# A change to a kernel

A Trainium2 kernel in raw Bass. Each change is traced through the code before it is run; then its result is given, and at the end why.

## The inputs

From the reference program:

~~~python
kernel_name = 'mk_flamingo_gated_d1_seqx_r4_59f8c8'
~~~

The reference program's inputs, by name, type and shape:

~~~text
x: float32 [16, 112, 512]
ctx_1024: float32 [16, 375, 256]
g_xattn: float32 [1]
g_ffn: float32 [1]
L0_xattn_Wq: float32 [512, 512]
L0_xattn_bq: float32 [512]
L0_xattn_Wk: float32 [256, 512]
L0_xattn_bk: float32 [512]
L0_xattn_Wv: float32 [256, 512]
L0_xattn_bv: float32 [512]
L0_xattn_Wkv_dca: float32 [256, 1024]
L0_xattn_bkv_dca: float32 [1024]
L0_xattn_qn_w: float32 [32]
L0_xattn_qn_b: float32 [32]
L0_xattn_kn_w: float32 [32]
L0_xattn_kn_b: float32 [32]
L0_xattn_kn_dca_w: float32 [32]
L0_xattn_kn_dca_b: float32 [32]
L0_xattn_Wo: float32 [512, 512]
L0_xattn_bo: float32 [512]
L0_ffn_Wg: float32 [2, 512]
L0_ffn_W0a: float32 [1024, 512]
L0_ffn_b0a: float32 [1024]
L0_ffn_W0b: float32 [512, 1024]
L0_ffn_b0b: float32 [512]
L0_ffn_W1a: float32 [1024, 512]
L0_ffn_b1a: float32 [1024]
L0_ffn_W1b: float32 [512, 1024]
L0_ffn_b1b: float32 [512]
~~~

## The kernel

This version passes the check below. Parts that the changes do not touch are left out, as marked.

~~~python
from contextlib import ExitStack
import concourse.bass as bass
from concourse import mybir
F32 = mybir.dt.float32
F32R = mybir.dt.float32r
F16 = mybir.dt.float16
ALU = mybir.AluOpType
ACT = mybir.ActivationFunctionType
AX = mybir.AxisListType
P = 128
B, T, C = 16, 112, 512
S, CK, DCA = 375, 256, 16
H, HD = 16, 32
M = S - DCA
# ... lines 15 to 17 left out
KC, KK, KF = C // P, CK // P, F // P
ROWS = [P, P, M - 2 * P]
KEYS = [P, P, S - 2 * P]
G = 4
# ... lines 22 to 41 stand in the diff
    def before(self, use):
        bank = self.bank(use)
        return self.base[bank] + sum(self.bank(u) == bank for u in self.uses[:self.uses.index(use)])
    def after(self):
        return [self.base[k] + sum(self.bank(u) == k for u in self.uses) for k in range(BANKS)]
def at_least(eng, sem, value):
    if not (isinstance(value, int) and value <= 0):
# ... lines 49 to 57 stand in the diff
    with eng.Fori(0, PAIRS) as i:
        if chain:
# ... lines 60 to 75 stand in the diff
    def enter(self, i):
        self.before, self.n, self.base = self.n, 0, i * self.per_turn + self.n
    def leave(self, turns):
        assert self.n == self.per_turn, f"{self.n} own results a turn"
        self.n, self.base = self.before + turns * self.per_turn, 0
    def link(self, ins):
        ins.then_inc(self.sem, 1)
        self.n += 1
        self.eng.wait_ge(self.sem, self.base + self.n)
def one(n, size):
    return slice(n * size, (n + 1) * size) if isinstance(n, int) else bass.ds(n * size, size)
def transfers(n, par, more):
    return n * 8 + (16 * more - 8 * par)
def heads(ap):
    return ap.rearrange("p (h d) -> p h d", d=HD)
def build(nc, a, out):
    x1_dram = nc.dram_tensor("x1_scratch", (B * T, C + 2), F32, kind="Internal").ap()
    vd_dram = nc.dram_tensor("vd_scratch", (B * DCA, H * VW), F32, kind="Internal").ap()
    with ExitStack() as whole:
# ... lines 95 to 101 left out
        with ExitStack() as attention:
# ... lines 103 to 106 left out
            rows = {n: asb(f"row_{n}", [P, C]) for n in ("bq", "bk", "bv", "bo")}
            norms = {n: asb(f"row_{n}", [P, HD]) for n in ("qn_w", "qn_b", "kn_w", "kn_b")}
            kdT = asb("kdT", [P, H, B * DCA], F16)
# ... lines 110 to 112 left out
def prepare(nc, a, w, rows, norms, kdT, vd_dram, gates, identf, identh):
    with ExitStack() as ctx:
# ... lines 115 to 150 left out
        with nc.Block() as block:
            @block.sync
            def _(sp):
                def load(name, dst, src):
                    sp.dma_start(dst, src).then_inc(loaded[name], 16)
# ... lines 156 to 179 left out
                sp.wait_ge(vd_used, ND)
                sp.dma_start(vd_dram.rearrange("(t p) v -> p t v", p=P),
                             vd[:, :, :, :].rearrange("p t h v -> p t (h v)")).then_inc(vd_stored, 16)
                sp.wait_ge(vd_stored, 16)
            @block.gpsimd
            def _(pool):
                nc.gpsimd.memset(identf[:, :], 0.0).then_inc(idents, 1)
                pool.wait_ge(idents, 1)
                nc.gpsimd.affine_select(out=identf[:, :], in_=identf[:, :], compare_op=ALU.not_equal, fill=1.0,
                                        base=0, pattern=[[-1, P]], channel_multiplier=1).then_inc(idents, 1)
# ... lines 190 to 220 left out
                link(nc.vector.tensor_scalar(rows["bo"][:, :], rows["bo"][:, :], gates[:, 0:1], None, ALU.mult))
# ... lines 222 to 253 left out
            def _(act):
                def hi(n):
                    name = order[n]
                    if name in ("wkd", "wk", "wq"):
                        act.wait_ge(centered, 1 + ("wkd", "wk", "wq").index(name))
# ... lines 259 to 300 left out
def attend(nc, a, w, rows, norms, kdT, vd_dram, gates, identf, identh, x1_dram):
    with ExitStack() as ctx:
# ... lines 303 to 308 left out
        x_raw = [sb(f"x_raw{i}", [T, C]) for i in range(2)]
        xb = [sb(f"xb{i}", [T, C]) for i in range(2)]
        y_raw = [sb(f"y_raw{i}", [P, KK, S]) for i in range(2)]
        y_hi, y_lo = sb("y_hi", [P, KK, S], F32R), sb("y_lo", [P, KK, S], F32R)
        xn = sb("xn", [T, C])
        x_hi, x_lo = sb("x_hi", [P, KC, T], F32R), sb("x_lo", [P, KC, T], F32R)
# ... lines 315 to 319 left out
        kT = [sb(f"kT{i}", [P, H, S + 1], F16) for i in range(2)]
        qT = [sb(f"qT{i}", [P, H, T], F16) for i in range(2)]
# ... lines 322 to 328 left out
        cm, cd = sb("cm", [T, G, HD]), sb("cd", [T, G, HD])
        ctxn = sb("ctxn", [T, H, HD])
        c_hi, c_lo = sb("c_hi", [P, KC, T], F32R), sb("c_lo", [P, KC, T], F32R)
# ... lines 332 to 336 left out
        w_ready = [sem(f"work_ready{i}") for i in range(BANKS)]
        w_free = [sem(f"work_free{i}") for i in range(BANKS)]
        x_in, y_in, vd_in, x1_out = ([sem(f"{n}{i}") for i in range(2)] for n in ("x_in", "y_in", "vd_in", "x1_out"))
        consts = sem("consts_ready")
        own_v, own_a, own_p = sem("vector_own2"), sem("scalar_own2"), sem("pool_own2")
# ... lines 342 to 346 left out
        def wait_free(pe, st, use):
            at_least(pe, w_free[st.bank(use)], st.before(use))
        def wait_ready(eng, st, use):
# ... lines 350 to 355 stand in the diff
            link(nv.tensor_tensor(out_, guess, guess, ALU.mult))
            link(nv.tensor_tensor(out_, out_, v, ALU.mult))
            link(nv.tensor_scalar(out_, out_, -0.5, 1.5, ALU.mult, ALU.add))
            link(nv.tensor_tensor(out_, out_, guess, ALU.mult))
        with nc.Block() as block:
            @block.sync
            def _(sp):
                def load(n, par):
                    at_least(sp, s["x_normed"], n - 1)
                    at_least(sp, s["xb_ready"], n - 1)
                    sp.dma_start(x_raw[par][:, :], a["x"].rearrange("b t c -> (b t) c")[one(n, T), :])\
                        .then_inc(x_in[par], 16)
                    at_least(sp, s["y_lo_ready"], n - 1)
                    sp.dma_start(y_raw[par][:, :, :], a["ctxT"].rearrange("b (k p) m -> p (b k) m", p=P)
                                 [:, one(n, KK), :]).then_inc(y_in[par], 16)
                def dca_values(n, par):
                    at_least(sp, s["pv_ready"], NG * (n - 1))
                    sp.dma_start(v_last[par][ROWS[2]:KEYS[2], :, :],
                                 vd_dram[one(n, DCA), :].rearrange("k (h v) -> k h v", h=H)).then_inc(vd_in[par], 16)
                def store(n, par):
                    sp.wait_ge(s["x1_ready"], n + 1)
                    sp.dma_start(x1_dram[one(n, T), :], x1[par][:, :]).then_inc(x1_out[par], 16)
                for par in range(2):
                    sp.sem_inc(x1_out[par], 1)
                sp.wait_ge(consts, 1)
# ... lines 381 to 393 stand in the diff
            @block.vector
            def _(dve):
                chain = Chain(dve, own_v, VECTOR_OWN)
# ... lines 397 to 403 left out
                for i in range(2):
                    link(nv.memset(v_main[i][:, :, :, HD + 1:], 0.0))
                    link(nv.memset(v_main[i][:, :, :, HD:HD + 1], 1.0))
                    link(nv.memset(v_last[i][:, :, HD + 1:], 0.0))
                    last = nv.memset(v_last[i][:, :, HD:HD + 1], 1.0)
# ... lines 409 to 444 stand in the diff
                    dve.wait_ge(s["high_ready"], n + 1)
                    nv.tensor_copy(stack[0:m, :, second:second + HD], stack[0:m, :, 0:HD])\
                        .then_inc(s["copied_ready"], 1)
                def maxima(b, g, lo, up):
                    for h in range(lo, up):
                        n = b * H + (G * g + h)
                        dve.wait_ge(s["top_ready"], n + 1)
                        nv.tensor_reduce(nmax[:, h, 0:1], top[h % 2][0:T, 0:M], AX.X, ALU.max, negate=True)
                        nv.tensor_reduce(nmax[:, h, 1:2], top[h % 2][0:T, M:S], AX.X, ALU.max, negate=True)\
                            .then_inc(s["top_free"], 1)
                def shifts(b, g):
                    dve.wait_ge(s["top_free"], b * H + G * (g + 1))
                    hs = shift[:, G * g:G * g + G, :]
                    link(nv.tensor_scalar(hs[:, :, 0:2], nmax[:, :, :], 1.0 / UNIT, None, ALU.mult))
                    nv.scalar_tensor_tensor(out=hs[:, :, 2:4], in0=nmax[:, :, :], scalar=1.0 / UNIT,
                                            in1=hs[:, :, 0:2], op0=ALU.mult, op1=ALU.subtract)\
                        .then_inc(s["shift_ready"], 1)
                def context(st, use, g):
# ... lines 463 to 474 left out
                def key_copy(st, tile):
                    k = int(tile[2])
                    wait_ready(dve, st, tile)
                    nv.tensor_copy(kT[1 - st.parity][:, 8:16, k * P:k * P + ROWS[k]], halves(tile, st, ROWS[k]))\
                        .then_inc(w_free[st.bank(tile)], 1)
                def low_rows(st, use, lo, hi, hi_sem, value):
                    wait_ready(dve, st, use)
                    dve.wait_ge(hi_sem, value)
                    nv.tensor_tensor(lo[:, :, :].rearrange("p k t -> p (k t)"), work[st.bank(use)][:, 0:KC * T],
                                     hi[:, :, :].rearrange("p k t -> p (k t)"), ALU.subtract)\
# ... lines 485 to 509 stand in the diff
                        nv.scalar_tensor_tensor(out=x1[npar][:, 0:C], in0=work[st.bank("Wo")][0:T, :],
                                                scalar=gates[0:T, 0:1], in1=xb[npar][:, :],
                                                op0=ALU.mult, op1=ALU.add).then_inc(w_free[st.bank("Wo")], 1)
                        dve.wait_ge(w_free[st.bank("Wo")], st.before("Wo") + 1)
                        link(nv.bn_stats(bn[:, :], x1[npar][:, 0:C]))
# ... lines 515 to 555 stand in the diff
                chain = Chain(act, own_a, SCALAR_OWN)
# ... lines 557 to 569 stand in the diff
                def row_guess(n):
                    act.wait_ge(s["x_var"], n + 1)
                    link(ns.activation(xln[:, :], xve[:, :], ACT.Ln))
                    ns.activation(xy[:, :], xln[:, :], ACT.Exp, scale=-0.5).then_inc(s["x_rsqrt"], 1)
                def context_high(n, par):
                    act.wait_ge(y_in[par], transfers(n, par, 1))
                    ns.activation(y_hi[:, :, :], y_raw[par][:, :, :], ACT.Copy).then_inc(s["y_hi_ready"], 1)
                def copy_pv(b, g):
                    act.wait_ge(s["pv_ready"], b * NG + (g + 1))
# ... lines 579 to 588 stand in the diff
                    at_least(act, s["pv_ready"], b * NG + (g - 1))
                    for k in range(3):
                        n = b * (3 * NG) + (3 * g + k)
                        act.wait_ge(s["score_ready"], n + 1)
                        ns.activation(p[g % 2][k][0:KEYS[k], :], score[(3 * g + k) % 2][0:KEYS[k], 0:G * T],
                                      ACT.Exp, scale=SCALE).then_inc(s["exp_ready"], 1)
                def values(st, tile):
                    k, par = int(tile[1]), 1 - st.parity
                    wait_ready(act, st, tile)
                    dst = v_last[par][0:ROWS[2], :, 0:HD] if k == 2 else v_main[par][:, k, :, 0:HD]
                    ns.activation(dst, heads(work[st.bank(tile)][0:ROWS[k], :]), ACT.Copy)\
                        .then_inc(w_free[st.bank(tile)], 1)
                def key_copy(st, tile):
                    k = int(tile[2])
                    wait_ready(act, st, tile)
                    ns.activation(kT[1 - st.parity][:, 0:8, k * P:k * P + ROWS[k]], halves(tile, st, ROWS[k]),
                                  ACT.Copy).then_inc(w_free[st.bank(tile)], 1)
                def query_copy(st, j):
                    use = f"qt{j}"
                    wait_ready(act, st, use)
                    ns.activation(qT[1 - st.parity][:, 8 * j:8 * j + 8, :], halves(use, st, T), ACT.Copy)\
                        .then_inc(w_free[st.bank(use)], 1)
                def high_rows(st, use, hi, done):
                    wait_ready(act, st, use)
# ... lines 613 to 673 stand in the diff
                    link(ng.tensor_tensor(heads(ka[0:m, :]), heads(kn[0:m, :]),
                                          norms[kind + "_w"][0:m, :].unsqueeze(1).to_broadcast([m, H, HD]), ALU.mult))
# ... lines 676 to 682 stand in the diff
                                     stacks[tile][0:m, :, 0:HD], ALU.subtract).then_inc(s["low_ready"], 1)
                    pool.wait_ge(s["low_ready"], n + 1)
                def context_low(n, par):
                    pool.wait_ge(s["y_hi_ready"], n + 1)
# ... lines 687 to 710 stand in the diff
                nt = nc.tensor
                def three(dst, m, left, right, depth, cols):
                    parts = [(k, i, j) for k in range(depth) for i, j in ((0, 0), (0, 1), (1, 0))]
                    for n, (k, i, j) in enumerate(parts):
# ... lines 715 to 717 left out
                def turn_rows(st, use, src):
                    wait_free(pe, st, use)
                    for k in range(KC):
                        last = nt.transpose(work[st.bank(use)][:, k * T:(k + 1) * T], src[:, k * P:(k + 1) * P],
                                            identf[0:T, 0:T])
                    last.then_inc(w_ready[st.bank(use)], 1)
                def project(st, tile):
                    k = int(tile[1])
# ... lines 726 to 733 stand in the diff
                    dst = halves(use, st, m)
                    for h in range(8):
                        last = nt.transpose(dst[:, h, :], stacks[tile][0:m, 8 * j + h, :], identh[0:m, 0:m])
                    last.then_inc(w_ready[st.bank(use)], 1)
                def tops(b, par, g, lo, up):
                    for h in range(lo, up):
                        n = b * H + (G * g + h)
# ... lines 741 to 757 stand in the diff
                            last = nt.matmul(score[(3 * g + k) % 2][0:KEYS[k], h * T:(h + 1) * T],
                                             kT[st.parity][:, G * g + h, k * P:k * P + KEYS[k]],
                                             qT[st.parity][:, G * g + h, :], start=True, stop=True)
                        last.then_inc(s["score_ready"], 1)
                def weigh(st, g):
                    pe.wait_ge(s["exp_ready"], st.b * (3 * NG) + 3 * (g + 1))
                    at_least(pe, s["ctx_copied"], st.b * NG + g)
                    if g == 0:
                        pe.wait_ge(vd_in[st.parity], transfers(st.b, st.parity, 1))
# ... lines 767 to 774 left out
                def turn_context(st, use, b, g):
                    pe.wait_ge(s["ctx_copied"], b * NG + (g + 1))
                    wait_free(pe, st, use)
                    for h in range(G):
                        last = nt.transpose(work[st.bank(use)][0:T, h * VW:(h + 1) * VW],
# ... lines 780 to 859 stand in the diff
    TURNS = B // G // 2
    SLOTS = 4
    NQ = 2 * KF
    with ExitStack() as ctx:
# ... lines 864 to 902 left out
        with nc.Block() as block:
            @block.sync
            def _(sp):
                sp.dma_start(stats[:, :, :], x1_dram.rearrange("(b t) c -> t b c", t=T)[:, :, C:C + 2])\
                    .then_inc(s["stats_in"], 16)
                for par in range(2):
                    sp.sem_inc(s[f"out_done{par}"], 1)
                for e in range(2):
                    sp.dma_start(up_b[:, e, :], a[f"b{e}a"]).then_inc(s["rows_in"], 16)
                sp.dma_start(b0[:, :], a["b0b"].unsqueeze(0).to_broadcast([T, C])).then_inc(s["rows_in"], 16)
                sp.dma_start(b1[:, :], a["b1b"].unsqueeze(0).to_broadcast([T, C])).then_inc(s["rows_in"], 16)
                sp.dma_start(wg[:, :], a["Wg"][0:1, :].to_broadcast([T, C])).then_inc(s["rows_in"], 16)
                sp.dma_start(junk[:, :], a["Wg"][1:2, :].to_broadcast([T, C])).then_inc(s["rows_in"], 16)
                for n, (e, kind, k) in enumerate(chunks):
                    if n >= 2:
                        sp.wait_ge(s["w_lo_ready"], n - 1)
# ... lines 919 to 921 left out
                    sp.dma_start(dst, src).then_inc(s[f"w_in{n % 2}"], 16)
                with sp.Fori(0, TURNS) as i:
                    for par in range(2):
                        sp.wait_ge(s[f"out_done{par}"], i * (16 * G) + 1)
                        sp.dma_start(x1[par][:, :, :], x1_dram.rearrange("(b t) c -> t b c", t=T)
                                     [:, bass.ds(i * (2 * G) + par * G, G), :]).then_inc(s[f"x1_in{par}"], 16)
                    for par in range(2):
                        for t in range(G):
                            sp.wait_ge(s["final"], i * (2 * G) + (par * G + t + 1 + CREDIT["final"]))
# ... lines 931 to 933 left out
                for par in range(2):
                    sp.wait_ge(s[f"out_done{par}"], TURNS * 16 * G + 1)
            @block.vector
            def _(dve):
# ... lines 938 to 942 left out
                def prelude(i, par):
# ... lines 944 to 958 left out
                    for t in range(G):
                        dve.wait_ge(s["biased"], i * (2 * G) + (par * G + t + 1))
                        nv.scalar_tensor_tensor(out=x1[par][:, t, 0:C], in0=b0[:, :],
                                                scalar=scale[par][:, 0, t:t + 1], in1=x1[par][:, t, 0:C],
                                                op0=ALU.mult, op1=ALU.add).then_inc(s["based"], 1)
# ... lines 964 to 968 left out
                nv.tensor_scalar(rs_ve[:, :], stats[:, :, 1], EPS_ROW, None, ALU.add).then_inc(s["rs_var"], 1)
# ... lines 970 to 1024 left out
            def _(act):
                ns = nc.scalar
# ... lines 1027 to 1052 left out
            def _(pe):
                nt = nc.tensor
                pe.sem_inc(s["down_ready"], CREDIT["down_ready"])
                def up(i, par, q):
# ... lines 1057 to 1061 left out
                    parts = [(k, x, y) for k in range(KC) for x, y in ((0, 0), (0, 1), (1, 0))]
# ... lines 1063 to 1124 left out
~~~

## The check

Each version is built for the chip and then run in the instruction-level simulator with its race detector on. The run must end, and the outputs must be finite and agree with the reference within bounds. A version can fail by a data race, a semaphore race, a deadlock, NaN or inf, wrong values, a read of memory that it has not written, or a refusal by the build. The simulator fills memory that was never written with NaN and refuses most reads of bytes that still belong to an earlier tile. The race detector takes semaphore waits and drains, with what follows from them, as order. Queue order serves between TensorE's matmuls and transposes, except in the row-tile case below; on another engine it does not order a compute instruction's write after an earlier compute instruction's read, whatever the distance. It also counts as data races, when nothing orders them, two engines on one PSUM bank and 32-partition quadrant, reads included; two matmuls from different row tiles of one tiling mode into one bank and quadrant; and two Pool instructions in which different Q7 cores both read or both write the same 16 partitions, the cores being counted from each operand's start partition. A wait on an engine's compute instruction covers its earlier compute instructions. Most reads of SBUF or PSUM bytes last written under another tensor's name are refused, padding included.

## Change 1, to the kernel above

~~~diff
--- before.py
+++ after.py
@@ -22,20 +22,22 @@
 NG = H // G
 UNIT = 64.0
 VW = 66
-USES = ["mt0", "ct3", "xT", "K0", "V0", "cT", "Wo",
-        "mt1", "ct0", "Q", "K1", "V1",
-        "mt2", "ct1", "kt00", "kt01", "qt0", "qt1", "K2", "V2",
-        "mt3", "ct2", "kt10", "kt11", "kt20", "kt21"]
-OF_C = {"mt0", "mt1", "mt2", "mt3", "ct0", "ct1", "ct2"}
+USES = ["ct3", "V0", "V1", "cT", "K2", "V2", "kt00", "kt01", "mt1",
+        "ct0", "qt0", "qt1", "xT", "Wo", "kt10", "kt11", "K0", "mt2",
+        "ct1", "Q", "kt20", "kt21", "mt3",
+        "ct2", "K1", "mt0"]
+OF_C = {"mt1", "mt2", "mt3", "ct0", "ct1", "ct2"}
 OF_D = {"ct3", "cT", "Wo"}
+OF_E = {"xT", "K0", "Q", "K1"}
 BANKS = 3
 VECTOR_OWN, SCALAR_OWN, POOL_OWN = 86, 10, 8
 CHAIN = ["K0", "Q", "K1", "K2"]
 class Step:
-    def __init__(self, b, parity, a, c, d, base, pre=True):
-        self.b, self.parity, self.a, self.c, self.d, self.base = b, parity, a, c, d, base
-        self.pre = a and pre
-        self.uses = [u for u in USES if (c if u in OF_C else d if u in OF_D else a)]
+    def __init__(self, b, parity, parts, base):
+        self.b, self.parity, self.base = b, parity, base
+        self.a, self.c, self.d, self.e = (x in parts for x in "acde")
+        self.uses = [u for u in USES if (self.c if u in OF_C else self.d if u in OF_D else
+                                         self.e if u in OF_E else self.a)]
     @staticmethod
     def bank(use):
         return USES.index(use) % BANKS
@@ -49,9 +51,11 @@
         eng.wait_ge(sem, value)
 PAIRS = (B - 4) // 2
 def run_steps(eng, body, chain=None):
-    st = Step(-1, 1, True, False, False, [0] * BANKS)
+    st = Step(-2, 0, "e", [0] * BANKS)
     body(st)
-    st = Step(0, 0, True, True, False, st.after())
+    st = Step(-1, 1, "ae", st.after())
+    body(st)
+    st = Step(0, 0, "ace", st.after())
     body(st)
     per = [sum(Step.bank(u) == k for u in USES) for k in range(BANKS)]
     start = st.after()
@@ -60,16 +64,16 @@
             chain.enter(i)
         for second in (0, 1):
             base = [i * (2 * per[k]) + (start[k] + second * per[k]) for k in range(BANKS)]
-            body(Step(i * 2 + (1 + second), 1 - second, True, True, True, base))
+            body(Step(i * 2 + (1 + second), 1 - second, "acde", base))
         if chain:
             chain.leave(PAIRS)
-    st = Step(B - 3, 1, True, True, True, [start[k] + 2 * PAIRS * per[k] for k in range(BANKS)])
+    st = Step(B - 3, 1, "acde", [start[k] + 2 * PAIRS * per[k] for k in range(BANKS)])
     body(st)
-    st = Step(B - 2, 0, True, True, True, st.after(), pre=False)
+    st = Step(B - 2, 0, "acd", st.after())
     body(st)
-    st = Step(B - 1, 1, False, True, True, st.after())
+    st = Step(B - 1, 1, "cd", st.after())
     body(st)
-    body(Step(B, 0, False, False, True, st.after()))
+    body(Step(B, 0, "d", st.after()))
 class Chain:
     def __init__(self, eng, sem, per_turn=0):
         self.eng, self.sem, self.n, self.base, self.per_turn = eng, sem, 0, 0, per_turn
@@ -350,6 +354,10 @@
             eng.wait_ge(w_ready[st.bank(use)], st.before(use) + 1)
         def wait_read(pe, st, use):
             pe.wait_ge(w_free[st.bank(use)], st.before(use) + 1)
+        def size_of(tile):
+            return T if tile == "Q" else ROWS[int(tile[1])]
+        def place(batch, tile):
+            return 4 * batch + CHAIN.index(tile)
         def halves(use, st, n):
             return work[st.bank(use)][:, :].bitcast(F16).rearrange("p (h k) -> p h k", h=8)[:, :, 0:n]
         def rstd(nv, link, out_, v, guess):
@@ -381,13 +389,18 @@
                 for n in range(2):
                     load(n, n)
                     dca_values(n, n)
-                with sp.Fori(0, (B - 2) // 2) as i:
+                load(2, 0)
+                load(3, 1)
+                dca_values(2, 0)
+                with sp.Fori(0, PAIRS) as i:
                     for par in range(2):
-                        n = i * 2 + (2 + par)
-                        load(n, par)
-                        dca_values(n, par)
+                        b = i * 2 + (1 + par)
                         store(i * 2 + par, par)
-                for n in (B - 2, B - 1):
+                        load(b + 3, par)
+                        dca_values(b + 2, 1 - par)
+                store(B - 4, 0)
+                dca_values(B - 1, 1)
+                for n in (B - 3, B - 2, B - 1):
                     store(n, n % 2)
                 for par in range(2):
                     sp.wait_ge(x1_out[par], 16 * (B // 2) + 1)
@@ -409,36 +422,40 @@
                     if i == 0:
                         link(last)
                 last.then_inc(consts, 1)
-                def row_norm(n, par):
+                def row_stats(n, par):
                     dve.wait_ge(x_in[par], transfers(n, par, 1))
                     link(nv.bn_stats(bn[:, :], x_raw[par][:, :]))
                     nv.memset(xve[:, :], 0.0)
                     link(nv.bn_aggr(mv[:, :], bn[:, :]))
                     nv.tensor_scalar(xve[:, :], mv[:, 1:2], EPS_ROW, None, ALU.add).then_inc(s["x_var"], 1)
+                def row_norm(n, par):
                     dve.wait_ge(s["x_rsqrt"], n + 1)
                     rstd(nv, link, xr[:, :], xve[:, :], xy[:, :])
                     nv.tensor_scalar(xn[:, :], x_raw[par][:, :], mv[:, 0:1], xr[:, :], ALU.subtract, ALU.mult)\
                         .then_inc(s["x_normed"], 1)
-                def add_bias(st, tile):
-                    m = T if tile == "Q" else ROWS[int(tile[1])]
+                def add_bias(st, batch, tile):
+                    m = size_of(tile)
+                    at_least(dve, s["normed"], place(batch, tile))
                     wait_ready(dve, st, tile)
                     nv.tensor_tensor(kb[0:m, :], work[st.bank(tile)][0:m, :],
                                      rows["bq" if tile == "Q" else "bk"][0:m, :], ALU.add)\
                         .then_inc(w_free[st.bank(tile)], 1)
-                def head_norm(st, tile):
-                    m, n = (T if tile == "Q" else ROWS[int(tile[1])]), 4 * (st.b + 1) + CHAIN.index(tile)
+                def head_var(batch, tile):
+                    m, n = size_of(tile), place(batch, tile)
                     dve.wait_ge(s["squared"], n + 1)
                     link(nv.tensor_reduce(r[0:m, :], heads(sq[0:m, :]), AX.X, ALU.add))
                     nv.tensor_scalar(ve[0:m, :], r[0:m, :], 1.0 / HD, EPS_HEAD, ALU.mult, ALU.add)\
                         .then_inc(s["var_ready"], 1)
+                def head_norm(batch, tile):
+                    m, n = size_of(tile), place(batch, tile)
                     dve.wait_ge(s["rsqrt_ready"], n + 1)
                     rstd(nv, link, r[0:m, :], ve[0:m, :], y[0:m, :])
                     at_least(dve, s["affine_ready"], n)
                     nv.tensor_tensor(heads(kn[0:m, :]), heads(kb[0:m, :]),
                                      r[0:m, :].unsqueeze(2).to_broadcast([m, H, HD]), ALU.mult)\
                         .then_inc(s["normed"], 1)
-                def high(st, tile):
-                    m, n = (T if tile == "Q" else ROWS[int(tile[1])]), 4 * (st.b + 1) + CHAIN.index(tile)
+                def high(batch, tile):
+                    m, n = size_of(tile), place(batch, tile)
                     stack, second = stacks[tile], 2 * HD if tile == "Q" else HD
                     dve.wait_ge(s["affine_ready"], n + 1)
                     nv.tensor_copy(stack[0:m, :, 0:HD], heads(ka[0:m, :])).then_inc(s["high_ready"], 1)
@@ -485,25 +502,45 @@
                         .then_inc(w_free[st.bank(use)], 1)
                 def body(st):
                     n, npar = st.b + 1, 1 - st.parity
-                    if not st.c and st.a:
-                        row_norm(0, 0)
+                    m = st.b + 2
                     if st.d:
                         context(st, "ct3", NG - 1)
+                    if st.a:
+                        high(n, "Q")
                     if st.c:
                         maxima(st.b, 1, 0, 2)
                     if st.a:
-                        low_rows(st, "xT", x_lo, x_hi, s["x_hi_ready"], n + 1)
-                        add_bias(st, "K0")
-                    if st.a:
-                        head_norm(st, "K0")
+                        head_var(n, "K1")
                     if st.c:
                         maxima(st.b, 1, 2, 4)
                         shifts(st.b, 1)
                     if st.a:
-                        high(st, "K0")
+                        head_norm(n, "K1")
+                    if st.e:
+                        row_stats(m, st.parity)
+                    if st.d:
+                        low_rows(st, "cT", c_lo, c_hi, s["c_hi_ready"], st.b)
+                    if st.e:
+                        row_norm(m, st.parity)
+                    if st.a:
+                        add_bias(st, n, "K2")
+                        key_copy(st, "kt01")
+                    if st.a:
+                        high(n, "K1")
+                    if st.c:
+                        context(st, "ct0", 0)
+                        maxima(st.b, 2, 0, 2)
+                    if st.a:
+                        head_var(n, "K2")
+                    if st.c:
+                        maxima(st.b, 2, 2, 4)
+                        shifts(st.b, 2)
+                    if st.a:
+                        head_norm(n, "K2")
+                    if st.e:
+                        low_rows(st, "xT", x_lo, x_hi, s["x_hi_ready"], m + 1)
                     if st.d:
                         d = st.b - 1
-                        low_rows(st, "cT", c_lo, c_hi, s["c_hi_ready"], st.b)
                         wait_ready(dve, st, "Wo")
                         dve.wait_ge(x1_out[npar], transfers(d, npar, 0) + 1)
                         dve.wait_ge(s["xb_ready"], st.b)
@@ -515,41 +552,40 @@
                         nv.memset(xve[:, :], 0.0)
                         nv.bn_aggr(x1[npar][:, C:C + 2], bn[:, :]).then_inc(s["x1_ready"], 1)
                         dve.wait_ge(s["x1_ready"], st.b)
-                    if st.c:
-                        context(st, "ct0", 0)
-                        maxima(st.b, 2, 0, 2)
-                    if st.a:
-                        add_bias(st, "Q")
-                        head_norm(st, "Q")
-                        high(st, "Q")
-                    if st.c:
-                        maxima(st.b, 2, 2, 4)
-                        shifts(st.b, 2)
-                    if st.a:
-                        add_bias(st, "K1")
-                        head_norm(st, "K1")
-                        high(st, "K1")
+                    if st.a:
+                        key_copy(st, "kt11")
+                    if st.e:
+                        add_bias(st, m, "K0")
+                    if st.a:
+                        high(n, "K2")
                     if st.c:
                         context(st, "ct1", 1)
                         maxima(st.b, 3, 0, 2)
-                    if st.a:
-                        key_copy(st, "kt01")
-                        add_bias(st, "K2")
-                        head_norm(st, "K2")
+                    if st.e:
+                        head_var(m, "K0")
                     if st.c:
                         maxima(st.b, 3, 2, 4)
                         shifts(st.b, 3)
-                    if st.a:
-                        high(st, "K2")
+                    if st.e:
+                        head_norm(m, "K0")
+                    if st.a:
+                        key_copy(st, "kt21")
+                    if st.e:
+                        add_bias(st, m, "Q")
+                    if st.e:
+                        high(m, "K0")
                     if st.c:
                         context(st, "ct2", 2)
                     if st.a:
-                        key_copy(st, "kt11")
-                        key_copy(st, "kt21")
-                        if st.pre:
-                            row_norm(n + 1, 1 - npar)
-                        maxima(n, 0, 0, 4)
+                        maxima(n, 0, 0, 2)
+                    if st.e:
+                        head_var(m, "Q")
+                    if st.a:
+                        maxima(n, 0, 2, 4)
                         shifts(n, 0)
+                    if st.e:
+                        head_norm(m, "Q")
+                        add_bias(st, m, "K1")
                 run_steps(dve, body, chain)
             @block.scalar
             def _(act):
@@ -557,13 +593,13 @@
                 link = chain.link
                 ns = nc.scalar
                 act.preload_act_table_set("natural_log_exp_and_others")
-                def square(st, tile):
-                    m, n = (T if tile == "Q" else ROWS[int(tile[1])]), 4 * (st.b + 1) + CHAIN.index(tile)
+                def square(st, batch, tile):
+                    m, n = size_of(tile), place(batch, tile)
                     wait_read(act, st, tile)
                     at_least(act, s["var_ready"], n)
                     ns.activation(sq[0:m, :], kb[0:m, :], ACT.Square).then_inc(s["squared"], 1)
-                def guess(st, tile):
-                    m, n = (T if tile == "Q" else ROWS[int(tile[1])]), 4 * (st.b + 1) + CHAIN.index(tile)
+                def guess(batch, tile):
+                    m, n = size_of(tile), place(batch, tile)
                     act.wait_ge(s["var_ready"], n + 1)
                     link(ns.activation(lnv[0:m, :], ve[0:m, :], ACT.Ln))
                     ns.activation(y[0:m, :], lnv[0:m, :], ACT.Exp, scale=-0.5).then_inc(s["rsqrt_ready"], 1)
@@ -579,10 +615,10 @@
                     ns.activation(ctxT_raw[:, G * g:G * g + G, :],
                                   pv[0:VW, 0:G * T].rearrange("v (h t) -> v h t", h=G), ACT.Copy)\
                         .then_inc(s["ctx_copied"], 1)
-                def shift_rows(st, g):
-                    use = f"mt{g}"
+                def shift_rows(st, use, g):
+                    par = st.parity if g else 1 - st.parity
                     wait_ready(act, st, use)
-                    ns.activation(qT[st.parity][3 * HD:P, G * g:G * g + G, :],
+                    ns.activation(qT[par][3 * HD:P, G * g:G * g + G, :],
                                   work[st.bank(use)][3 * HD:P, :].bitcast(F16)[:, 0:G * T]
                                   .rearrange("p (h t) -> p h t", h=G), ACT.Copy).then_inc(w_free[st.bank(use)], 1)
                 def exps(b, g):
@@ -613,61 +649,69 @@
                     ns.activation(hi[:, :, :].rearrange("p k t -> p (k t)"), work[st.bank(use)][:, 0:KC * T],
                                   ACT.Copy).then_inc(done, 1)
                 def body(st):
-                    n, npar = st.b + 1, 1 - st.parity
-                    if not st.c and st.a:
-                        context_high(0, 0)
-                        row_guess(0)
+                    n, npar, m = st.b + 1, 1 - st.parity, st.b + 2
                     if st.d:
                         copy_pv(st.b - 1, NG - 1)
                     if st.c:
-                        shift_rows(st, 0)
                         exps(st.b, 0)
                     if st.a:
-                        high_rows(st, "xT", x_hi, s["x_hi_ready"])
-                        square(st, "K0")
-                        guess(st, "K0")
+                        guess(n, "K1")
                         values(st, "V0")
+                        values(st, "V1")
                     if st.d:
                         high_rows(st, "cT", c_hi, s["c_hi_ready"])
+                    if st.a:
+                        values(st, "V2")
+                    if st.e:
+                        context_high(m, st.parity)
+                        row_guess(m)
+                    if st.a:
+                        key_copy(st, "kt00")
+                        square(st, n, "K2")
+                    if st.c:
+                        shift_rows(st, "mt1", 1)
                     if st.c:
                         copy_pv(st.b, 0)
-                        shift_rows(st, 1)
                         exps(st.b, 1)
                     if st.a:
-                        square(st, "Q")
-                        guess(st, "Q")
-                        square(st, "K1")
-                        guess(st, "K1")
-                        values(st, "V1")
-                    if st.c:
-                        copy_pv(st.b, 1)
-                        shift_rows(st, 2)
-                        exps(st.b, 2)
-                    if st.a:
-                        key_copy(st, "kt00")
+                        guess(n, "K2")
                         query_copy(st, 0)
                         query_copy(st, 1)
-                        square(st, "K2")
-                        guess(st, "K2")
-                        values(st, "V2")
+                    if st.e:
+                        high_rows(st, "xT", x_hi, s["x_hi_ready"])
+                    if st.a:
+                        key_copy(st, "kt10")
+                    if st.e:
+                        square(st, m, "K0")
+                    if st.c:
+                        shift_rows(st, "mt2", 2)
+                    if st.c:
+                        copy_pv(st.b, 1)
+                        exps(st.b, 2)
+                    if st.e:
+                        guess(m, "K0")
+                    if st.a:
+                        key_copy(st, "kt20")
+                    if st.e:
+                        square(st, m, "Q")
+                    if st.c:
+                        shift_rows(st, "mt3", 3)
                     if st.c:
                         copy_pv(st.b, 2)
-                        shift_rows(st, 3)
                         exps(st.b, 3)
-                    if st.a:
-                        key_copy(st, "kt10")
-                        key_copy(st, "kt20")
-                        if st.pre:
-                            context_high(n + 1, 1 - npar)
-                            row_guess(n + 1)
+                    if st.e:
+                        guess(m, "Q")
+                        square(st, m, "K1")
+                    if st.a:
+                        shift_rows(st, "mt0", 0)
                 run_steps(act, body, chain)
             @block.gpsimd
             def _(pool):
                 chain = Chain(pool, own_p, POOL_OWN)
                 link = chain.link
                 ng = nc.gpsimd
-                def affine(st, tile):
-                    m, n = (T if tile == "Q" else ROWS[int(tile[1])]), 4 * (st.b + 1) + CHAIN.index(tile)
+                def affine(batch, tile):
+                    m, n = size_of(tile), place(batch, tile)
                     kind = "qn" if tile == "Q" else "kn"
                     pool.wait_ge(s["normed"], n + 1)
                     at_least(pool, s["high_ready"], n)
@@ -676,7 +720,8 @@
                     ng.tensor_tensor(heads(ka[0:m, :]), heads(ka[0:m, :]),
                                      norms[kind + "_b"][0:m, :].unsqueeze(1).to_broadcast([m, H, HD]), ALU.add)\
                         .then_inc(s["affine_ready"], 1)
-                    pool.wait_ge(s["affine_ready"], n + 1)
+                def low(batch, tile):
+                    m, n = size_of(tile), place(batch, tile)
                     pool.wait_ge(s["high_ready"], n + 1)
                     at = HD if tile == "Q" else 2 * HD
                     ng.tensor_tensor(stacks[tile][0:m, :, at:at + HD], heads(ka[0:m, :]),
@@ -687,24 +732,30 @@
                     ng.tensor_tensor(y_lo[:, :, :], y_raw[par][:, :, :], y_hi[:, :, :], ALU.subtract)\
                         .then_inc(s["y_lo_ready"], 1)
                 def body(st):
-                    if not st.a:
-                        return
-                    n, npar = st.b + 1, 1 - st.parity
-                    if not st.c:
-                        context_low(0, 0)
-                    affine(st, "K0")
-                    if st.c:
+                    n, npar, m = st.b + 1, 1 - st.parity, st.b + 2
+                    if st.a:
+                        low(n, "Q")
+                        affine(n, "K1")
+                    if st.a:
+                        low(n, "K1")
+                    if st.e:
+                        context_low(m, st.parity)
+                    if st.a:
+                        ng.tensor_copy(kT[npar][:, :, M:S],
+                                       kdT[:, :, one(n, DCA)]).then_inc(s["kd_copied"], 1)
+                        affine(n, "K2")
+                    if st.a:
+                        low(n, "K2")
+                    if st.e:
+                        affine(m, "K0")
+                    if st.a:
                         at_least(pool, s["x1_ready"], st.b)
-                    pool.wait_ge(x_in[npar], transfers(n, npar, 1))
-                    ng.tensor_tensor(xb[npar][:, :], x_raw[npar][:, :], rows["bo"][0:T, :], ALU.add)\
-                        .then_inc(s["xb_ready"], 1)
-                    affine(st, "Q")
-                    affine(st, "K1")
-                    ng.tensor_copy(kT[npar][:, :, M:S],
-                                   kdT[:, :, one(n, DCA)]).then_inc(s["kd_copied"], 1)
-                    affine(st, "K2")
-                    if st.pre:
-                        context_low(n + 1, 1 - npar)
+                        pool.wait_ge(x_in[npar], transfers(n, npar, 1))
+                        ng.tensor_tensor(xb[npar][:, :], x_raw[npar][:, :], rows["bo"][0:T, :], ALU.add)\
+                            .then_inc(s["xb_ready"], 1)
+                    if st.e:
+                        low(m, "K0")
+                        affine(m, "Q")
                 run_steps(pool, body, chain)
             @block.tensor
             def _(pe):
@@ -726,8 +777,8 @@
                     wait_free(pe, st, tile)
                     three(work[st.bank(tile)][0:ROWS[k], :], ROWS[k], (y_hi, y_lo), w["w" + tile[0].lower()], KK,
                           (k * P,)).then_inc(w_ready[st.bank(tile)], 1)
-                def turn_stack(st, use, tile, j):
-                    m, n = (T if tile == "Q" else ROWS[int(tile[1])]), 4 * (st.b + 1) + CHAIN.index(tile)
+                def turn_stack(st, use, batch, tile, j):
+                    m, n = size_of(tile), place(batch, tile)
                     pe.wait_ge(s["copied_ready"], n + 1)
                     pe.wait_ge(s["low_ready"], n + 1)
                     wait_free(pe, st, use)
@@ -741,17 +792,15 @@
                         at_least(pe, s["top_free"], n - 1)
                         nt.matmul(top[h % 2][0:T, 0:S], qT[par][:, G * g + h, :], kT[par][:, G * g + h, 0:S],
                                   start=True, stop=True).then_inc(s["top_ready"], 1)
-                def turn_shift(st, g):
-                    use = f"mt{g}"
-                    pe.wait_ge(s["shift_ready"], st.b * NG + (g + 1))
+                def turn_shift(st, use, batch, g):
+                    pe.wait_ge(s["shift_ready"], batch * NG + (g + 1))
                     wait_free(pe, st, use)
                     dst = work[st.bank(use)][3 * HD:P, :].bitcast(F16)
                     for h in range(G):
                         last = nt.transpose(dst[:, h * T:(h + 1) * T], shift[:, G * g + h, :], identh[0:T, 0:T])
                     last.then_inc(w_ready[st.bank(use)], 1)
-                def scores(st, g):
-                    wait_read(pe, st, f"mt{g}")
-                    for k in range(3):
+                def scores(st, g, tiles):
+                    for k in tiles:
                         n = st.b * (3 * NG) + (3 * g + k)
                         at_least(pe, s["exp_ready"], n - 1)
                         for h in range(G):
@@ -780,80 +829,100 @@
                                             ctxT_raw[:, G * g + h, :], identf[0:VW, 0:VW])
                     last.then_inc(w_ready[st.bank(use)], 1)
                 def body(st):
-                    n, npar = st.b + 1, 1 - st.parity
-                    if st.c:
-                        turn_shift(st, 0)
-                        scores(st, 0)
+                    n, npar, m = st.b + 1, 1 - st.parity, st.b + 2
+                    if st.c:
+                        scores(st, 0, (0, 1))
                     if st.d:
                         turn_context(st, "ct3", st.b - 1, NG - 1)
                     if st.c:
                         tops(st.b, st.parity, 1, 0, 2)
-                    if st.a:
-                        pe.wait_ge(s["x_normed"], n + 1)
-                        turn_rows(st, "xT", xn)
-                        pe.wait_ge(s["y_hi_ready"], n + 1)
-                        pe.wait_ge(s["y_lo_ready"], n + 1)
-                        project(st, "K0")
+                        scores(st, 0, (2,))
+                    if st.a:
                         project(st, "V0")
-                    if st.c:
-                        tops(st.b, st.parity, 1, 2, 4)
+                        project(st, "V1")
                     if st.d:
                         pe.wait_ge(s["ctx_ready"], st.b * NG)
                         turn_rows(st, "cT", ctxn[:, :, :].rearrange("t h d -> t (h d)"))
+                    if st.c:
+                        tops(st.b, st.parity, 1, 2, 4)
+                    if st.a:
+                        project(st, "K2")
+                        project(st, "V2")
+                        turn_stack(st, "kt00", n, "K0", 0)
+                        turn_stack(st, "kt01", n, "K0", 1)
+                    if st.c:
+                        turn_shift(st, "mt1", st.b, 1)
+                        weigh(st, 0)
+                        wait_read(pe, st, "mt1")
+                    if st.c:
+                        scores(st, 1, (0, 1))
+                        turn_context(st, "ct0", st.b, 0)
+                        tops(st.b, st.parity, 2, 0, 2)
+                        scores(st, 1, (2,))
+                    if st.a:
+                        turn_stack(st, "qt0", n, "Q", 0)
+                        turn_stack(st, "qt1", n, "Q", 1)
+                    if st.e:
+                        pe.wait_ge(s["x_normed"], m + 1)
+                        turn_rows(st, "xT", xn)
+                    if st.d:
                         wait_free(pe, st, "Wo")
+                        pe.wait_ge(s["c_hi_ready"], st.b)
                         wait_read(pe, st, "cT")
-                        pe.wait_ge(s["c_hi_ready"], st.b)
                         three(work[st.bank("Wo")][0:T, :], T, (c_hi, c_lo), w["wo"], KC, (0,))\
                             .then_inc(w_ready[st.bank("Wo")], 1)
                     if st.c:
-                        weigh(st, 0)
-                    if st.c:
-                        turn_shift(st, 1)
-                        scores(st, 1)
-                        turn_context(st, "ct0", st.b, 0)
-                        tops(st.b, st.parity, 2, 0, 2)
-                    if st.a:
+                        tops(st.b, st.parity, 2, 2, 4)
+                    if st.a:
+                        turn_stack(st, "kt10", n, "K1", 0)
+                        turn_stack(st, "kt11", n, "K1", 1)
+                    if st.e:
+                        pe.wait_ge(s["y_hi_ready"], m + 1)
+                        pe.wait_ge(s["y_lo_ready"], m + 1)
+                        project(st, "K0")
+                    if st.c:
+                        turn_shift(st, "mt2", st.b, 2)
+                        weigh(st, 1)
+                        wait_read(pe, st, "mt2")
+                    if st.c:
+                        scores(st, 2, (0, 1))
+                        turn_context(st, "ct1", st.b, 1)
+                        tops(st.b, st.parity, 3, 0, 2)
+                        scores(st, 2, (2,))
+                    if st.e:
                         wait_free(pe, st, "Q")
                         wait_read(pe, st, "xT")
-                        pe.wait_ge(s["x_hi_ready"], n + 1)
+                        pe.wait_ge(s["x_hi_ready"], m + 1)
                         three(work[st.bank("Q")][0:T, :], T, (x_hi, x_lo), w["wq"], KC, (0,))\
                             .then_inc(w_ready[st.bank("Q")], 1)
+                    if st.c:
+                        tops(st.b, st.parity, 3, 2, 4)
+                    if st.a:
+                        turn_stack(st, "kt20", n, "K2", 0)
+                        turn_stack(st, "kt21", n, "K2", 1)
+                    if st.c:
+                        turn_shift(st, "mt3", st.b, 3)
+                        weigh(st, 2)
+                        wait_read(pe, st, "mt3")
+                    if st.c:
+                        scores(st, 3, (0, 1))
+                        turn_context(st, "ct2", st.b, 2)
+                    if st.a:
+                        pe.wait_ge(s["kd_copied"], n + 1)
+                        wait_read(pe, st, "kt20")
+                        wait_read(pe, st, "kt21")
+                        tops(n, npar, 0, 0, 2)
+                    if st.c:
+                        scores(st, 3, (2,))
+                    if st.e:
                         project(st, "K1")
-                        project(st, "V1")
-                    if st.c:
-                        tops(st.b, st.parity, 2, 2, 4)
-                        weigh(st, 1)
-                    if st.c:
-                        turn_shift(st, 2)
-                        scores(st, 2)
-                        turn_context(st, "ct1", st.b, 1)
-                        tops(st.b, st.parity, 3, 0, 2)
-                    if st.a:
-                        turn_stack(st, "kt00", "K0", 0)
-                        turn_stack(st, "kt01", "K0", 1)
-                        turn_stack(st, "qt0", "Q", 0)
-                        turn_stack(st, "qt1", "Q", 1)
-                        project(st, "K2")
-                        project(st, "V2")
-                    if st.c:
-                        tops(st.b, st.parity, 3, 2, 4)
-                        weigh(st, 2)
-                    if st.c:
-                        turn_shift(st, 3)
-                        scores(st, 3)
-                        turn_context(st, "ct2", st.b, 2)
-                    if st.a:
-                        turn_stack(st, "kt10", "K1", 0)
-                        turn_stack(st, "kt11", "K1", 1)
-                        turn_stack(st, "kt20", "K2", 0)
-                        turn_stack(st, "kt21", "K2", 1)
+                    if st.a:
+                        tops(n, npar, 0, 2, 4)
+                        turn_shift(st, "mt0", n, 0)
                     if st.c:
                         weigh(st, 3)
                     if st.a:
-                        pe.wait_ge(s["kd_copied"], n + 1)
-                        for use in ("kt11", "kt20", "kt21"):
-                            wait_read(pe, st, use)
-                        tops(n, npar, 0, 0, 4)
+                        wait_read(pe, st, "mt0")
                 run_steps(pe, body, None)
 def experts(nc, a, gates, identf, x1_dram, out):
     N = G * T
~~~

### Trace

1. Hunks in order.
- `USES` is reordered and split into the sets a, c, d and e; `mt0` moves from c to a. `Step` takes `parts`.
- `run_steps` gains step -2 "e", so batch m = b+2 starts one step earlier. Steps B-2, B-1 and B run "acd", "cd" and "d".
- `size_of` and `place` are added. SP reorders `load`, `dca_values` and `store`.
- DVE splits `row_norm` and `head_norm` and adds a `normed` wait in `add_bias`. ACT gets new orders, and `mt0` writes `qT[1 - st.parity]`.
- Pool splits `low` from `affine` and drops a wait on `affine_ready`.
- PE splits `scores`, drops the `kt11` read wait and waits for `mt0` at the end of the step.

2. Banks. The 26 indices run ct3 0, V0 1, V1 2, cT 3, K2 4, V2 5, kt00 6, kt01 7, mt1 8, ct0 9, qt0 10, qt1 11, xT 12, Wo 13, kt10 14, kt11 15, K0 16, mt2 17, ct1 18, Q 19, kt20 20, kt21 21, mt3 22, ct2 23, K1 24, mt0 25. PE's body issues exactly this order, so each `before(use)` equals the real count. Every use is freed once: context, `low_rows`, `add_bias`, the odd `kt` and Wo by DVE; `values`, the even `kt`, `qt` and `mt` by ACT. Per bank, `wait_free` makes use and free strictly serial.

3. Loop bases: steps -2, -1 and 0 run outside, the loop covers b = 1..12 with PAIRS 6, and 13 starts at `start[k] + 2 * PAIRS * per[k]`. Own results per steady step: ACT has four `guess` and one `row_guess` = 5, 10 a pair. Pool has four `affine` links, 8 a pair. DVE makes the same calls as before, only split, so 86 stays.

4. SP. load(2) needs `xb_ready` 1 (step -1). load(3) needs 2 (step 0). dca(2) needs `pv_ready` 4 (end of step 0). Loop i=0: store(0) in step 1, load(4) needs `xb_ready` 3 (step 1, n=2), dca(3) needs 8; then store(1) in step 2, load(5), dca(4). Each load arrives one step before its use at m. At i=5: store(10), load(14), dca(13); store(11), load(15), dca(14). The tail issues store(12), dca(15), and stores 13 to 15. All 16 are covered, and parities agree.

5. Is y_hi overwritten while V0, V1, K2 or V2 of n still read it? `context_high(m)` follows `values(st, "V2")` on ACT, whose wait covers PE's V2 and all before. Pool's `y_lo` write waits `y_hi_ready` m+1, so it is behind the same point. K0 and K1 of m come later on PE, with waits on both at K0.

6. The kb chain: places 4n+2, 4n+3, 4m, 4m+1 occur in rising order. `add_bias(K1 of m)` waits `normed` 4m+2, which covers the Q normalisation reading kb and r, and its `squared` wait. `head_var` then rewrites r safely. `sq` waits `var_ready`; y and lnv are released through the linked `rstd` and the next `var_ready`.

7. Pool dropped `pool.wait_ge(s["affine_ready"], n + 1)`. Does `low` read ka unordered? It waits `high_ready` n+1, and DVE's `high` waited `affine_ready` n+1, so the order follows. ka's rewrite: `low` ends with `pool.wait_ge(s["low_ready"], n + 1)`, and every `low` precedes the next `affine`: low Q, affine K1, low K1, affine K2, low K2, affine K0, low K0, affine Q.

8. Stacks. Their allocation is left out, so sharing between K0 and K2 must be allowed for. `high(n, "K2")` comes after DVE's `kt01` copy, and `high(m, "K0")` after the `kt21` copy; both waits cover PE's reads. Q is rewritten at the next step, after DVE waited on `kt11` and later uses, behind qt1. K1 is behind the previous `kt11`.

9. kT. The kd copy into `kT[npar]` must follow PE's scores of b-1. In step 14 there is no `context_low`. There `affine(n, "K1")` waits `normed`, then `rsqrt_ready`, which ACT raised after exps(b-1, 3) had waited on all scores. That closes it without `context_low`.

10. Removed `kt11` wait: kt11 and kt21 share bank 0, so the wait on kt21 covers it, kt00 too. kt01 and qt0 lie in bank 1: in step -1 the `wait_free` for Q covers them through K0; in step 14 mt3 does. kt10 and qt1 are covered by kt20 in bank 2.

11. `mt0` rows. tops(n, 0) reads qT group 0 before `shift_ready` can arrive, and ACT's overwrite follows. PE ends with `wait_read(pe, st, "mt0")` before the next step's scores(0). nmax: each `turn_shift` stands before the next group's first `tops`, including mt3 before tops(n, 0) and mt0 before tops(1), so the next maxima follow the shift's read.

12. Split scores: n stays sequential, and n=12b+2 waits exp 12b+1, which exps(0) supplies after `copy_pv(b-1, 3)`. n=12b+11 waits 12b+10, after `copy_pv(2)`, for which weigh(2) was issued. query_copy's overwrite of qT follows exps(b-1, 3).

13. xve, mv and bn: `row_stats` opens and `row_norm` ends before Wo clears xve; `rstd` is linked. `bn` in the next `row_stats` is behind `x1_ready`. mv and xn were last used before PE's xT, which DVE waited past in the previous step.

14. Deadlock, steady step. PE cT needs ctx_ready from ct3. K2 needs V0 freed, which needs ACT past guess(n, K1), var after maxima(1, 0..2), tops already issued. kt00 needs cT freed; DVE reaches it before `row_norm`. `row_norm` needs ACT past V2, which PE reaches free of DVE. kt01 needs K2's add_bias, next on DVE. Wo needs qt0 freed; ACT needs var K2, which precedes maxima(2, 2..4). K0 needs Wo freed. mt2 needs kt10 freed. mt2's read needs square K0, thus add_bias K0, after kt11; all issued. mt3 needs Q freed, after DVE's kt21, whose bank needs ct1 freed earlier. K1 needs ct2 freed, before maxima(n, 0). mt0's reader follows square K1, which needs add_bias K1, needing guess Q; ACT issued it earlier. No cycle appears.

15. Edges. Step -2: K0, Q share bank 1, xT, K1 bank 0; Q waits K0 freed and xT read, both reachable, with high K0 placed after add_bias Q and waited on only by Pool. Step 16: Wo needs `xb_ready` 16, given in step 14. v_main writes for n follow `copy_pv(st.b - 1, 3)`, covering weigh of b-1.

16. Weighing. No fault appeared. The riskiest access is the early `qT`/`mt0` write, closed by `wait_read(pe, st, "mt0")` and the `shift_ready` wait; next is the kd copy in step 14, closed through `normed`. Left-out lines of `context` and `weigh` are the remaining uncertainty. The forecast is a pass.

Verdict before the run: it passes the check (chance of passing: 87 in 100).

### Result

The version passed the check.

## Why change 1 passed

A near version failed with a data race:

~~~text
RaceCondition: Single-core race (core 0)
WRITE(t_kb) without proper synchronization with prior op READ(t_kb) which is DVE instruction #97, but this WRITE is only synchronized with DVE instructions through #96.
Prior Instruction I-534 : DVE TensorTensor wait:S[vector_own2]>=26 out=[dt.float32@t_kn_set:[[512, 128], [1, 512]]] in=[dt.float32@t_kb_set:[[512, 128], [1, 512]], dt.float32@t_r_set:[[16, 128], [1, 16], [0, 32]]] op=AluOpType.mult  update:S[normed]++1
[cut]
~~~

From that version to this one:

~~~diff
--- before.py
+++ after.py
@@ -434,6 +434,7 @@
                     nv.tensor_scalar(xn[:, :], x_raw[par][:, :], mv[:, 0:1], xr[:, :], ALU.subtract, ALU.mult)\
                         .then_inc(s["x_normed"], 1)
-                def add_bias(st, tile):
-                    m = T if tile == "Q" else ROWS[int(tile[1])]
+                def add_bias(st, batch, tile):
+                    m = size_of(tile)
+                    at_least(dve, s["normed"], place(batch, tile))
                     wait_ready(dve, st, tile)
                     nv.tensor_tensor(kb[0:m, :], work[st.bank(tile)][0:m, :],
@@ -523,5 +524,5 @@
                         row_norm(m, st.parity)
                     if st.a:
-                        add_bias(st, "K2")
+                        add_bias(st, n, "K2")
                         key_copy(st, "kt01")
                     if st.a:
@@ -555,5 +556,5 @@
                         key_copy(st, "kt11")
                     if st.e:
-                        add_bias(st, "K0")
+                        add_bias(st, m, "K0")
                     if st.a:
                         high(n, "K2")
@@ -571,5 +572,5 @@
                         key_copy(st, "kt21")
                     if st.e:
-                        add_bias(st, "Q")
+                        add_bias(st, m, "Q")
                     if st.e:
                         high(m, "K0")
@@ -585,5 +586,5 @@
                     if st.e:
                         head_norm(m, "Q")
-                        add_bias(st, "K1")
+                        add_bias(st, m, "K1")
                 run_steps(dve, body, chain)
             @block.scalar
~~~

The fragile place is the single buffer `kb`. `head_norm` reads it on DVE in the multiply that increments `normed`, and the next `add_bias` on DVE overwrites it. The old body put `high` between them. Its wait on `affine_ready` n + 1 implied `normed` n + 1, because Pool's `affine` waits for that. Now `add_bias(st, m, "Q")` stands before `high(m, "K0")`, and `add_bias(st, m, "K1")` directly follows `head_norm(m, "Q")`. What keeps both right is `at_least(dve, s["normed"], place(batch, tile))`: for Q it waits for 4m + 1, for K1 for 4m + 2, which is the preceding tile's multiply.

The near version lacks this wait. Its message names the prior read as a DVE TensorTensor on `t_kb` and `t_r`, with `update:S[normed]++1`, and says the write is synchronised only through #96, not #97. The 128 partitions rule out Q (112 rows) and K2 (103). The pair is likely `head_norm` of K0 and `add_bias` of Q in the first step; the message does not print the writing instruction. `wait_ready` does not help for this pair, since PE's projection of Q does not wait for that multiply.

The deciding rule is the check's: outside TensorE, queue order does not order a compute instruction's write after an earlier compute instruction's read.

On a chip. No chip run of this version is shown, and a pass in the simulator leaves that open.

The trace in hindsight. The forecast was right. Step 6 decided it: it names the `normed` wait of 4m+2 and the multiply's read of `kb`, but only for Q then K1, not the likely failing pair K0 then Q.
Step 14, "K1 needs ct2 freed": K1 has index 24, bank 0, and ct2 has 23, bank 2; K1 waits behind kt21, index 21.
Step 14, "which PE reaches free of DVE": before V2 PE waits on `ctx_ready` and `top_free`, both incremented by DVE, though ahead of `row_norm`.
Step 15, "waited on only by Pool": `high` itself has DVE wait on `high_ready`, and `turn_stack` waits on `copied_ready` in the next step.
Step 8 allowed for unprinted stack sharing, and `context` and `weigh` were partly left out. The pass settles those doubts for the simulator.

To carry over. When software pipelining moves the next write of a single buffer ahead of the call whose wait used to cover its last read, look for a semaphore wait that covers that read, even when both instructions are on the Vector engine.
